# A change to a kernel

A Trainium2 kernel in raw Bass. Each change is traced through the code before it is run; then its result is given, and at the end why.

## The inputs

From the reference program:

~~~python
kernel_name = 'mk_conv_preact_d4_conv_nhwc128_r2_9071e2'
~~~

The reference program's inputs, by name, type and shape:

~~~text
x: float32 [16, 48, 48, 64]
L0_conv_Wf: float32 [64, 132]
L0_conv_bf: float32 [132]
L0_conv_k0: float32 [3, 3, 1, 64]
L0_conv_k1: float32 [5, 5, 1, 64]
L0_conv_k2: float32 [7, 7, 1, 64]
L0_conv_Wh: float32 [64, 64]
L0_conv_bh: float32 [64]
L0_conv_gamma: float32 [64]
L0_conv_beta: float32 [64]
L0_conv_Wp: float32 [64, 64]
L0_conv_bp: float32 [64]
L1_conv_ln_w: float32 [64]
L1_conv_ln_b: float32 [64]
L1_conv_w1: float32 [512, 64]
L1_conv_w2: float32 [64, 256]
L2_conv_A_kernel: float32 [64, 7, 7]
L2_conv_B_kernel: float32 [64, 7, 7]
L2_conv_gate_A_kernel: float32 [64, 7, 7]
L2_conv_gate_B_kernel: float32 [64, 7, 7]
L2_conv_W_out: float32 [64, 64]
L2_conv_b_out: float32 [64]
L3_conv_kernel: float32 [3, 3, 64, 64]
L3_conv_bias: float32 [64]
L3_conv_offset_w: float32 [3, 3, 64, 18]
L3_conv_offset_b: float32 [18]
~~~

## The kernel

This version passes the check below. Parts that the changes do not touch are left out, as marked.

~~~python
import concourse.bass as bass
from concourse import mybir
from collections import namedtuple
from contextlib import ExitStack
FP32 = mybir.dt.float32
BF16 = mybir.dt.bfloat16
I32 = mybir.dt.int32
U32 = mybir.dt.uint32
ALU = mybir.AluOpType
ACT = mybir.ActivationFunctionType
AX = mybir.AxisListType
B, H, W, C = 16, 48, 48, 64
HW = H * W
PITCH = W + 4
PP = PITCH + W
NR = H // 2
# ... lines 17 to 31 left out
class Link:
    def __init__(self, eng, sem, per):
        self.eng, self.sem, self.per, self.base, self.n = eng, sem, per, 0, 0
    def image(self, index, done=0):
        self.base, self.n = index * self.per, done
    def __call__(self, ins):
        self.n += 1
        ins.then_inc(self.sem, 1)
        self.eng.wait_ge(self.sem, self.base + self.n)
def halves(ap):
    return ap[0:W], ap[PITCH:PP]
def bc(ap, shape, axis):
    return ap.unsqueeze(axis).to_broadcast(shape)
def sems(nc, ctx, names):
    handles = [nc.alloc_semaphore(name=n) for n in names.split()]
    def give_back():
        nc.clear_and_free_semaphores(handles)
        nc.all_engine_barrier()
    ctx.callback(give_back)
    return namedtuple("Semaphores", names)(*handles)
class Tensors:
    def __init__(self, nc, ctx, ins, out):
        def sb(name, shape, dt=FP32):
            return ctx.enter_context(nc.sbuf_tensor(name, shape, dt))
# ... lines 56 to 84 left out
        self.apatch = sb("apatch", [PP, C, 4])
        self.gt = sb("gt", [C, B])
def apv(t, offset, dims):
    return bass.AP(t.tensor, t.offset + offset, dims)
def phase_prep(nc, T):
    I = T.ins
    with ExitStack() as ctx:
        def sb(name, shape, dt=FP32):
            return ctx.enter_context(nc.sbuf_tensor(name, shape, dt))
        S = sems(nc, ctx, "p_load p_taps p_const p_dve p_pe p_zero p_pad p_toep")
# ... lines 95 to 114 left out
        e2 = sb("e2", [128, 256])
# ... lines 116 to 121 left out
        psb = ctx.enter_context(nc.psum_tensor("psb", [128, 8, 128], BF16))
# ... lines 123 to 150 left out
        def _(sp):
# ... lines 152 to 159 left out
            for i in range(7):
                h = (i - 3) % H
                slot, par = ((h - (H - 4)) // 2) % (H // 2), h % 2
                for j in range(7):
                    p = par * PITCH + W - 1 - (j - 3) % W
                    src = I["L2_conv_A_kernel"][:, i, j:j + 1].rearrange("c j -> j c")
                    with nc.allow_non_contiguous_dma(reason="few weights"):
                        sp.dma_start(T.apatch[p:p + 1, :, slot], src).then_inc(S.p_load, 16)
# ... lines 168 to 184 left out
        def _(pool):
            nc.gpsimd.memset(T.apatch[:, :, :], 0.0)
# ... lines 187 to 211 left out
        def _(dve):
            link = Link(dve, S.p_dve, 0)
# ... lines 214 to 251 left out
            link(v.reciprocal(rc1[:, :], sc1[:, :]))
# ... lines 253 to 268 left out
            link(v.reciprocal(rc2[:, :], sc2[:, :]))
            link(v.tensor_scalar(w2s[:, :], w2s[:, :], rc2[:, 0:1], None, ALU.mult))
            quantise(w2s[:, :], e2[0:C, :], w2s[:, :])
# ... lines 272 to 278 left out
            for t in range(2):
                v.tensor_copy(T.wa[:, 128 * t:128 * t + 128], psb[0:C, t, :])
                v.tensor_copy(T.wb1[:, 128 * t:128 * t + 128], psb[:, 2 + t, :])
                v.tensor_copy(T.wb2[:, 128 * t:128 * t + 128], psb[0:C, 4 + t, :])
# ... lines 283 to 285 left out
        def _(pe):
# ... lines 287 to 290 left out
            for t in range(2):
                nc.tensor.transpose(psb[0:C, t, :], wab[:, t, :], T.identb[:, :])
                nc.tensor.transpose(psb[:, 2 + t, :], hm[:, t, :, :].rearrange("p a c -> p (a c)"), T.identb[:, :])
                nc.tensor.transpose(psb[0:C, 4 + t, :], parts[:, 2, t, :], T.identb[:, :])
# ... lines 295 to 297 left out
class GroupNorm:
    def __init__(self, nc, ctx, T, np_, tiles, tag, sq=None):
        def sb(name, shape):
            return ctx.enter_context(nc.sbuf_tensor(tag + name, shape, FP32))
        self.nc, self.T, self.np_, self.tiles = nc, T, np_, tiles
# ... lines 303 to 310 left out
        self.squared, self.reduced, self.summed, self.var, self.rstd = \
            [ctx.enter_context(nc.semaphore(tag + n)) for n in ("squared", "reduced", "summed", "var", "rstd")]
# ... lines 313 to 349 left out
def pair_dma(nc, eng, tile, dram, n, sem, load):
    for h, part in enumerate(halves(tile)):
        side = dram[bass.ds(n, 1), h, :, :, :].rearrange("a w r c -> (a w) r c")
        with nc.allow_non_contiguous_dma(reason="256-byte rows"):
            eng.dma_start(part, side).then_inc(sem, 16) if load else eng.dma_start(side, part).then_inc(sem, 16)
def phase_a(nc, T):
    xd = T.ins["x"].rearrange("b (r h) w c -> b h w r c", h=2)
    qd = T.q.rearrange("b (r h w) c -> b h w r c", h=2, w=W)
    with ExitStack() as ctx:
        def sb(name, shape, dt=FP32):
            return ctx.enter_context(nc.sbuf_tensor("a_" + name, shape, dt))
        QG, CG = 8, 6
        S = sems(nc, ctx, "a_x_in0 a_x_in1 a_x_used a_ones a_xn a_dve a_xt_full a_xt_free a_q_full a_c_full a_q_free a_c_free a_q_ready a_q_out0 a_q_out1")
# ... lines 363 to 374 left out
        def _(sp):
# ... lines 376 to 384 left out
            with sp.Fori(0, B // 2 - 1) as i:
# ... lines 386 to 393 left out
        def _(pool):
# ... lines 395 to 397 left out
            with pool.Fori(0, B) as n:
                gn.pool_rstd(pool, n)
        @block.scalar
        def _(act):
# ... lines 402 to 424 left out
            with act.Fori(0, B // 2 - 1) as i:
# ... lines 426 to 433 left out
        def _(dve):
            link = Link(dve, S.a_dve, 5)
# ... lines 436 to 447 left out
            def copies(n):
                for g in range(NR // CG):
                    dve.wait_ge(S.a_c_full, n * (NR // CG) + g + 1)
                    dst = T.R[:, :, bass.ds(n * NR + CG * g, CG)].rearrange("p c r -> p r c")
                    nc.vector.tensor_copy(dst, psc[g % 2][:, :, :]).then_inc(S.a_c_free, 1)
            normalise(0, 0, 0)
            with dve.Fori(0, B // 2 - 1) as i:
# ... lines 455 to 462 left out
        def _(pe):
            def image(n, u, ahead):
                pe.wait_ge(S.a_xn, n + 1)
                for g in range(NR // 4):
                    pe.wait_ge(S.a_xt_free, n * (NR // 4) + g + 1)
                    for k in range(4):
                        last = nc.tensor.transpose(pst[g % 2][:, k, :], xn[:, u, 4 * g + k, :], T.ident[0:PP, 0:PP])
                    last.then_inc(S.a_xt_full, 1)
                if ahead:
                    gn.pe_sum(pe, n + 1)
                pe.wait_ge(S.a_xt_free, (n + 1) * (NR // 4) + 2)
                for g in range(NR // QG):
                    pe.wait_ge(S.a_q_free, n * (NR // QG) + g + 1)
                    for k in range(QG):
                        last = nc.tensor.matmul(psq[g][:, k, :], xt[:, QG * g + k, :], T.wf[:, 0:C], start=True, stop=True)
                    last.then_inc(S.a_q_full, 1)
                for g in range(NR // CG):
                    pe.wait_ge(S.a_c_free, n * (NR // CG) + g + 1)
                    for k in range(CG):
                        nc.tensor.matmul(psc[g % 2][:, k, 0:C], xm[:, CG * g + k, :], T.wf[:, C:2 * C], start=True, stop=True)
                        last = nc.tensor.matmul(psc[g % 2][:, k, C:C + 4], xt[:, CG * g + k, :], T.wf[:, 2 * C:132], start=True, stop=True)
                    last.then_inc(S.a_c_full, 1)
            gn.pe_sum(pe, 0)
            with pe.Fori(0, B // 2 - 1) as i:
# ... lines 487 to 496 left out
def phase_b(nc, T):
    HALO = 2
    WB = NR + 2 * HALO
    NS = 4
    with ExitStack() as ctx:
        def sb(name, shape, dt=FP32):
            return ctx.enter_context(nc.sbuf_tensor("b_" + name, shape, dt))
        S = sems(nc, ctx, "b_zero b_in0 b_c0 b_c1 b_c2 b_g0 b_g1 b_g2 b_acc b_dve b_t_free b_mean b_ctx b_mir "
# ... lines 505 to 515 left out
        psg = ctx.enter_context(nc.psum_tensor("b_psg", [C, B], FP32))
        block = ctx.enter_context(nc.Block())
        mid = slice(HALO, HALO + NR)
        def steps(eng, body):
            for c in range(NS):
                body(c, c, (True, c >= 1, c >= 2))
            with eng.Fori(1, C // NS) as i:
                for k in range(NS):
                    body(NS * i + k, k, (True, True, True))
            for c in (C, C + 1):
                body(c, c % NS, (False, c == C, True))
        @block.sync
        def _(sp):
            def load(c, k):
                sp.wait_ge(S.b_t_free, c + 1)
                for hi in range(2):
                    src = bass.AP(T.zl0.tensor, T.zl0.offset + ORG + PITCH * (1 - hi) - (W - 1) + c * ZL0, [[1, W], [1, TL0]])
                    sp.dma_start(halves(tt[k])[hi][:, :], src).then_inc(t_in[k], 16)
            sp.wait_ge(S.b_zero, 2 + 3 * NS)
            with sp.Fori(0, C // NS) as i:
# ... lines 536 to 538 left out
        def _(pool):
# ... lines 540 to 543 left out
            with pool.Fori(0, C // 2) as i:
                for k in range(2):
                    c = 2 * i + k
                    pool.wait_ge(S.b_c0, c + 1)
                    src = T.R[:, bass.ds(c, 1), :].rearrange("p a (b r) -> p (a b) r", b=B)
                    nc.gpsimd.tensor_copy(b0[k][:, :, mid], src).then_inc(S.b_in0, 1)
        @block.tensor
        def _(pe):
# ... lines 552 to 556 left out
            def body(c, k, on):
                for l in range(3):
# ... lines 559 to 572 left out
                    if l == 2:
                        pe.wait_ge(S.b_acc, NS + ch)
                        nc.tensor.matmul(psm[:, :, :], T.mirror[:, :], b2[kk][:, :, mid], start=True, stop=True).then_inc(S.b_mir, 1)
# ... lines 576 to 580 left out
            with pe.Fori(1, C // NS) as i:
# ... lines 582 to 587 left out
            for b in range(B):
                last = nc.tensor.matmul(psg[:, b:b + 1], csum[:, :, b], T.onesp[:, 0:1], start=True, stop=True)
            last.then_inc(S.b_ctx, 1)
        @block.scalar
        def _(act):
            act.wait_ge(S.b_zero, 2 + 3 * NS)
            def body(c, k, on):
                for l in range(3):
# ... lines 596 to 600 left out
                    dst = ((b1[kk], b2[kk])[l][:, :, mid] if l < 2 else b3[kk % 2][:, :, :])
                    nc.scalar.activation(dst, ps[l][kk % 2][:, :, :], ACT.Gelu).then_inc((S.b_g0, S.b_g1, S.b_g2)[l], 1)
            steps(act, body)
            act.wait_ge(S.b_ctx, 1)
            nc.scalar.activation(T.gt[:, :], psg[:, :], ACT.Gelu, scale=2.0)
        @block.vector
        def _(dve):
            link = Link(dve, S.b_dve, 4)
            dve.sem_inc(S.b_acc, NS)
            def one(c, k):
                link.image(c)
                rc = T.R[:, bass.ds(c, 1), :].rearrange("p a (b r) -> p (a b) r", b=B)
                gate = [T.R[:, C + l, :].rearrange("p (b r) -> p b r", b=B) for l in range(3)]
                dve.wait_ge(S.b_g2, c + 1)
                nc.vector.tensor_reduce(csum[:, bass.ds(c, 1), :].rearrange("p a b -> p (a b)"), b3[k % 2][:, :, :], AX.X, ALU.add).then_inc(S.b_mean, 1)
                link(nc.vector.tensor_tensor(rc, b1[k][:, :, mid], gate[0], ALU.mult))
                dve.wait_ge(S.b_mir, c + 1)
                link(nc.vector.tensor_tensor(tmp[:, :, :], psm[:, :, :], gate[1], ALU.mult))
                link(nc.vector.tensor_tensor(rc, rc, tmp[:, :, :], ALU.add))
                link(nc.vector.tensor_tensor(tmp[:, :, :], b3[k % 2][:, :, :], gate[2], ALU.mult))
                nc.vector.tensor_tensor(rc, rc, tmp[:, :, :], ALU.add).then_inc(S.b_acc, 1)
            with dve.Fori(0, C // NS) as i:
                for k in range(NS):
                    one(NS * i + k, k)
def phase_c(nc, T):
# ... lines 626 to 629 left out
    with ExitStack() as ctx:
        def sb(name, shape, dt=FP32):
            return ctx.enter_context(nc.sbuf_tensor("c_" + name, shape, dt))
        S = sems(nc, ctx, "c_x_in0 c_x_in1 c_q_in0 c_q_in1 c_ones c_cs c_cs_used c_t_full c_t_free c_gw c_gwc c_gwr c_m_full c_m_free c_xo c_sq "
# ... lines 634 to 652 left out
        def _(sp):
# ... lines 654 to 663 left out
            with sp.Fori(1, B // 2) as i:
# ... lines 665 to 675 left out
        def _(pool):
# ... lines 677 to 680 left out
            def inputs(n):
                pool.wait_ge(S.c_cs_used, n + 1)
                src = T.R[:, :, bass.ds(n * NR, NR)].rearrange("p c r -> p r c")
# ... lines 684 to 689 left out
            with pool.Fori(0, B // 2 - 1) as i:
# ... lines 691 to 697 left out
        def _(pe):
# ... lines 699 to 732 left out
            with pe.Fori(0, B // 2 - 1) as i:
# ... lines 734 to 740 left out
        def _(act):
            act.sem_inc(S.c_t_free, 2)
            act.wait_ge(S.c_ones, 1)
            def first(n, u, turn):
                nc.scalar.activation(gw[0:C, 0:1], T.gt[:, bass.ds(n, 1)], ACT.Copy).then_inc(S.c_gwc, 1)
# ... lines 746 to 757 left out
            with act.Fori(0, B // 2 - 1) as i:
# ... lines 759 to 765 left out
        def _(dve):
            v = nc.vector
            link = Link(dve, S.c_dve, 4)
# ... lines 769 to 800 left out
            with dve.Fori(0, B // 2 - 1) as i:
# ... lines 802 to 812 left out
def phase_l1(nc, T):
    sd, od = (t.rearrange("b (j p) c -> b p j c", p=128) for t in (T.x1, T.x2))
    with ExitStack() as ctx:
        def sb(name, shape, dt=FP32):
            return ctx.enter_context(nc.sbuf_tensor("l_" + name, shape, dt))
        S = sems(nc, ctx, "l_in0 l_in1 l_dve l_xn l_sqh l_var l_rstd l_hq l_ht_full l_tr_free l_tr_full l_ab_full l_relu l_fs l_gs l_g "
# ... lines 819 to 821 left out
        F = 4 * C
# ... lines 823 to 829 left out
        eg = sb("eg", [128, J, F])
# ... lines 831 to 846 left out
        def _(sp):
            def load(n, u):
                with nc.allow_non_contiguous_dma(reason="256-byte rows"):
                    sp.dma_start(xs[:, u, :, :], sd[bass.ds(n, 1), :, :, :].rearrange("a p j c -> (a p) j c")).then_inc(lin[u], 16)
            def store(n, u):
                sp.wait_ge(S.l_x2, n + 1)
                with nc.allow_non_contiguous_dma(reason="256-byte rows"):
                    sp.dma_start(od[bass.ds(n, 1), :, :, :].rearrange("a p j c -> (a p) j c"), xs[:, u, :, :]).then_inc(lout[u], 16)
            load(0, 0)
            load(1, 1)
            with sp.Fori(1, B // 2) as i:
# ... lines 858 to 866 left out
        def _(pool):
            with pool.Fori(0, B) as n:
# ... lines 869 to 872 left out
        def _(pe):
# ... lines 874 to 880 left out
            def image(n, u, ahead):
                for j in range(J):
                    if j % 6 == 0:
                        pe.wait_ge(S.l_tr_free, n * NT + j // 6 + 3)
                    pe.wait_ge(S.l_g, n * J + j + 1)
                    p = pab[j % 3]
                    nc.tensor.matmul(p[:, 0, :], ht[0:C, j, :], T.wa[:, :], start=True, stop=True)
                    nc.tensor.matmul(p[:, 1, :], ht[:, j, :], T.wb1[:, :], start=True, stop=False)
                    nc.tensor.matmul(p[:, 1, :], ht[0:C, j, :], T.wb2[:, :], start=False, stop=True).then_inc(S.l_ab_full, 1)
                if ahead:
                    gn.pe_sum(pe, n + 1)
                pe.wait_ge(S.l_gq, 2 * n + 2)
                for k in range(J // 3):
                    pe.wait_ge(S.l_tr_free, n * NT + J // 6 + k + 1)
                    for t in range(6):
                        last = nc.tensor.transpose(ptr[(u * NT + J // 6 + k) % 2][:, t, :], gq[:, 3 * k + t // 2, 128 * (t % 2):128 * (t % 2) + 128], T.identb[:, :])
                    last.then_inc(S.l_tr_full, 1)
                for k in range(J // 6):
                    pe.wait_ge(S.l_tr_free, n * NT + J // 6 + 2 * k + 4)
                    pe.wait_ge(S.l_o_free, n * (J // 6) + k + 1)
                    for t in range(6):
                        for m in range(6):
                            last = nc.tensor.matmul(pso[(u * (J // 6) + k) % 2][:, t, :], gt[:, 6 * k + t, m % 2, :], T.w2q[:, m // 2, m % 2, :],
                                                    start=(m == 0), stop=(m == 5))
                    last.then_inc(S.l_o_full, 1)
                if ahead:
                    h_transposes(n + 1, 1 - u)
            gn.pe_sum(pe, 0)
            h_transposes(0, 0)
            with pe.Fori(0, B // 2 - 1) as i:
# ... lines 911 to 915 left out
        def _(act):
# ... lines 917 to 924 left out
            def image(n, i, u, ahead):
                for j in range(J):
                    act.wait_ge(S.l_ab_full, n * J + j + 1)
                    act.wait_ge(S.l_g, n * J + j + 1)
                    nc.scalar.activation(ra[:, j % 3, :], pab[j % 3][:, 0, :], ACT.Relu).then_inc(S.l_relu, 1)
                if ahead:
                    act.wait_ge(lin[1 - u], 16 * (i + 1 + u))
                    gn.act_square(act, xs[:, 1 - u, :, :], n + 1)
                act.wait_ge(S.l_fs, n + 1)
                for j in range(J):
                    if ahead and j == 6:
                        square_h(n + 1)
                    last = nc.scalar.activation(g[:, j, :], g[:, j, :], ACT.Copy, scale=fs[:, j:j + 1])
                    if j in (J // 2 - 1, J - 1):
                        last.then_inc(S.l_gs, 1)
                for k in range(J // 3):
                    act.wait_ge(S.l_tr_full, n * NT + J // 6 + k + 1)
                    nc.scalar.activation(gt[:, 3 * k:3 * k + 3, :, :].rearrange("p j a t -> p (j a) t"), ptr[(u * NT + J // 6 + k) % 2][:, :, :], ACT.Copy).then_inc(S.l_tr_free, 1)
                if ahead:
                    h_out(n + 1, 1 - u)
# ... lines 945 to 948 left out
            with act.Fori(0, B // 2 - 1) as i:
# ... lines 950 to 954 left out
        def _(dve):
            v = nc.vector
            link = Link(dve, S.l_dve, 22)
            glink = Link(dve, S.l_gl, 10)
# ... lines 959 to 985 left out
            def h_of(n):
# ... lines 987 to 993 left out
                link(v.reciprocal(fs[:, :], am[:, :]))
# ... lines 995 to 1003 left out
            def g_scale(n):
# ... lines 1005 to 1008 left out
                glink(v.reciprocal(fs[:, :], so[:, :]))
                v.tensor_tensor(fs[:, :], fs[:, :], sx2[:, :], ALU.mult).then_inc(S.l_fs, 1)
            def g_quantised(n):
                for half in range(2):
                    part = slice(J // 2 * half, J // 2 * (half + 1))
                    dve.wait_ge(S.l_gs, 2 * n + half + 1)
                    quantise(glink, g[:, part, :], eg[:, part, :], gq[:, part, :], S.l_gq)
# ... lines 1016 to 1021 left out
            def image(n, i, u, ahead):
                g_of(n)
                if ahead:
                    sums(n + 1, i + u, 1 - u)
                g_scale(n)
                if ahead:
                    normalise(n + 1, 1 - u)
                g_quantised(n)
                if ahead:
                    h_of(n + 1)
                result(n, u)
            sums(0, 0, 0)
            normalise(0, 0)
            h_of(0)
            with dve.Fori(0, B // 2 - 1) as i:
                for u in range(2):
                    image(2 * i + u, i, u, True)
            image(B - 2, B // 2 - 1, 0, True)
            image(B - 1, B // 2 - 1, 1, False)
def phase_d0(nc, T):
    sd = T.x2.rearrange("b (r h w) c -> b h w r c", h=2, w=W)
    with ExitStack() as ctx:
        def sb(name, shape, dt=FP32):
            return ctx.enter_context(nc.sbuf_tensor("n_" + name, shape, dt))
        S = sems(nc, ctx, "n_in0 n_in1 n_used n_zero n_dve n_scaled n_done")
        x_in = (S.n_in0, S.n_in1)
        gn = GroupNorm(nc, ctx, T, PP, NR, "n_gn_")
        xs = sb("xs", [PP, 2, NR, C])
        xa = sb("xa", [PP, 2, NR, C])
        block = ctx.enter_context(nc.Block())
        @block.sync
        def _(sp):
            sp.wait_ge(S.n_zero, 1)
            with sp.Fori(0, B // 2) as i:
                for u in range(2):
                    sp.wait_ge(S.n_used, 2 * i + u + 1)
                    pair_dma(nc, sp, xs[:, u, :, :], sd, 2 * i + u, x_in[u], True)
        @block.gpsimd
        def _(pool):
            nc.gpsimd.memset(xs[:, :, :, :], 0.0).then_inc(S.n_zero, 1)
            with pool.Fori(0, B) as n:
                gn.pool_rstd(pool, n)
        @block.scalar
        def _(act):
            with act.Fori(0, B // 2) as i:
                for u in range(2):
                    act.wait_ge(x_in[u], 32 * (i + 1))
                    gn.act_square(act, xs[:, u, :, :], 2 * i + u)
        @block.vector
        def _(dve):
            link = Link(dve, S.n_dve, 4)
            dve.sem_inc(gn.reduced, 1)
            dve.sem_inc(S.n_used, 2)
            def sums(n, i, u):
                dve.wait_ge(x_in[u], 32 * (i + 1))
                gn.dve_sums(dve, xs[:, u, :, :], n)
            def image(n, i, u, ahead):
                if ahead:
                    sums(n + 1, i + u, 1 - u)
                link.image(n, 3)
                gn.dve_scale(dve, link, n)
                nc.vector.tensor_tensor(xa[:, u, :, :], xs[:, u, :, :], gn.rows(gn.a), ALU.mult).then_inc(S.n_used, 1)
                if ahead:
                    link.image(n + 1)
                    gn.dve_var(dve, link, n + 1)
                dve.wait_ge(S.n_used, n + 3)
                dst = T.R[:, 0:C, bass.ds(n * NR, NR)].rearrange("p c r -> p r c")
                nc.vector.tensor_tensor(dst, xa[:, u, :, :], gn.rows(gn.d), ALU.add).then_inc(S.n_done, 1)
                dve.wait_ge(S.n_done, n + 1)
            link.image(0)
            sums(0, 0, 0)
            gn.dve_var(dve, link, 0)
            with dve.Fori(0, B // 2 - 1) as i:
                for u in range(2):
                    image(2 * i + u, i, u, True)
            image(B - 2, B // 2 - 1, 0, True)
            image(B - 1, B // 2 - 1, 1, False)
        @block.tensor
        def _(pe):
            with pe.Fori(0, B) as n:
                gn.pe_sum(pe, n)
def phase_d(nc, T):
    HL, HRT = 2, 4
    WD = NR + HL + HRT
    AR = 4
# ... lines 1107 to 1113 stand in the diff
        eg = [sb(f"eg{k}", [PP, B, NR]) for k in range(2)]
# ... lines 1115 to 1122 stand in the diff
        psg = [ctx.enter_context(nc.psum_tensor(f"d_psg{k}", [PP, B, NR], FP32)) for k in range(2)]
        psa = [ctx.enter_context(nc.psum_tensor(f"d_psa{k}", [PP, B, AR], FP32)) for k in range(2)]
        block = ctx.enter_context(nc.Block())
        @block.sync
        def _(sp):
            sp.wait_ge(S.d_zero, 2)
            with sp.Fori(0, C // 2) as i:
                for k in range(2):
                    c = 2 * i + k
                    sp.wait_ge(S.d_t_used, c + 1)
                    for hi in range(2):
                        for ver, w0, nw in ((0, 3, W - 6), (1, 0, 3), (2, W - 3, 3)):
                            src = bass.AP(T.zl2.tensor, T.zl2.offset + c * (3 * ZL2) + ver * ZL2 + ORG + PITCH * (1 - hi) - (W - 1) + w0,
                                          [[1, nw], [1, TL2]])
                            dst = halves(tt[k])[hi][w0:w0 + nw, :, :].rearrange("p s t -> p (s t)")
                            sp.dma_start(dst, src).then_inc(t_in[k], 16)
        @block.gpsimd
        def _(pool):
            for k in range(2):
                nc.gpsimd.memset(tt[k][:, :, :], 0.0).then_inc(S.d_zero, 1)
            with pool.Fori(0, C // 2) as i:
                for k in range(2):
                    c = 2 * i + k
                    pool.wait_ge(S.d_t_used, c + 1)
                    src = T.R[:, bass.ds(c, 1), :].rearrange("p a (b r) -> p (a b) r", b=B)
                    nc.gpsimd.tensor_copy(st[k][:, :, HL:HL + NR], src)
                    nc.gpsimd.tensor_copy(st[k][:, :, 0:HL], src[:, :, NR - HL:NR])
                    nc.gpsimd.tensor_copy(st[k][:, :, HL + NR:WD], src[:, :, 0:HRT]).then_inc(S.d_st, 1)
        @block.tensor
        def _(pe):
            pe.sem_inc(S.d_t_used, 2)
            with pe.Fori(0, C // 2) as i:
                for k in range(2):
                    c = 2 * i + k
                    pe.wait_ge(t_in[k], 96 * (i + 1))
                    pe.wait_ge(S.d_st, c + 1)
                    pe.wait_ge(S.d_ps_free, c + 1)
                    for s, ps, r0, nr in ((1, psg, 0, NR), (2, psa, NR - 2, AR), (0, psb, 0, NR)):
                        last = conv_mms(nc, ps[k][:, :, :], lambda off: toeplitz(tt[k][:, s, :], 4 - 2 * off),
                                        lambda off: st[k][:, :, HL + r0 + off:HL + r0 + off + nr], 2)
                        if s:
                            last.then_inc(S.d_conv, 1)
# ... lines 1165 to 1227 stand in the diff
    x3t = T.x3.rearrange("b (j p) c -> b p j c", p=128)
    outd = T.out.rearrange("b h w c -> b (h w) c").rearrange("b (j p) c -> b p j c", p=128)
    tab = [t.rearrange("(y x) k -> x y k", y=H + 1) for t in T.table]
    KK, PAD = 9, W
    NI = J * KK * 2
    NBUF = 2
    with ExitStack() as ctx:
        def sb(name, shape, dt=FP32):
            return ctx.enter_context(nc.sbuf_tensor("e_" + name, shape, dt))
        S = sems(nc, ctx, "e_x2_in e_x3_out e_xr_in e_table e_out e_zero e_dve e_hs e_hs_used e_t_full e_t_free e_m_full e_x3 e_xn "
                          "e_idx e_idx_used e_w e_iota e_sv e_m_free "
                          "e_add e_sum e_g0a e_g0b e_g1a e_g1b e_vw e_v_full e_v_free e_o_full e_o_free e_ot e_xdup e_grid e_sp_go e_pool_go")
        gin = ((S.e_g0a, S.e_g0b), (S.e_g1a, S.e_g1b))
        PARTS = ((0, 4), (4, KK))
        xs = T.R[:, C:C + 4, :].rearrange("p a n -> p (a n)").rearrange("p (r c) -> p r c", c=C)
        hs = sb("hs", [PP, NR, C + 1])
        xn = sb("xn", [PP, NR, 2, C])
        gn = GroupNorm(nc, ctx, T, PP, NR, "e_gn_", sq=xn[:, :, 1, :])
        ht = sb("ht", [C + 1, NR, PP])
        xlr = sb("xlr", [128, PAD + HW + PAD])
        xc = sb("xc", [C + 1, PAD + HW + PAD])
        grid = sb("grid", [128, J, KK, 2])
        ti = sb("ti", [128, J], I32)
        pos = sb("pos", [128, J, KK, 2])
        tf = pos.rearrange("p j k t -> p (j k t)")
        fl = sb("fl", [128, J, KK, 2])
        wf = sb("wf", [128, J, KK, 2])
        wm = pos
        cw = sb("cw", [128, 2, J, KK, 4])
        idf = sb("idf", [128, J, KK])
        idx = sb("idx", [128, 2, J * KK], U32)
        gb = [sb(f"gb{k}", [128, KK * 4, C]) for k in range(NBUF)]
        vw = sb("vw", [128, 4, KK, C])
        sm = sb("sm", [128, KK, C])
        vt = sb("vt", [128, 4, 128])
        vt5 = sb("vt5", [C + 1, 128])
        xr = sb("xr", [128, J, C])
        psx = [ctx.enter_context(nc.psum_tensor(f"e_psx{k}", [128, 512], FP32)) for k in range(2)]
        psv = [ctx.enter_context(nc.psum_tensor(f"e_psv{k}", [128, 4, 128], FP32)) for k in range(2)]
        psw = ctx.enter_context(nc.psum_tensor("e_psw", [128, 2, 128], FP32))
        pso = [ctx.enter_context(nc.psum_tensor(f"e_pso{k}", [128, 6, C], FP32)) for k in range(2)]
        block = ctx.enter_context(nc.Block())
        GT, GM = NR // 4, NR // 8
        XG = 2 * GT + GM + 1
        @block.sync
        def _(sp):
            def first(n, nu):
                pair_dma(nc, sp, xs[:, :, :], x2d, n, S.e_x2_in, True)
                sp.wait_ge(S.e_x3, n + 1)
                sp.sem_inc(S.e_sp_go, 1)
                pair_dma(nc, sp, xs[:, :, :], x3d, n, S.e_x3_out, False)
                sp.wait_ge(S.e_xn, n + 1)
                sp.sem_inc(S.e_sp_go, 1)
                for dy in range(2):
                    for dx in range(2):
                        for h, part in enumerate(halves(xn)):
                            y0 = h - dy + 1
                            dst = tab[nu][1 - dx:1 - dx + W, y0:y0 + 2 * NR - 1:2, (2 * dy + dx) * C:(2 * dy + dx + 1) * C]
                            with nc.allow_non_contiguous_dma(reason="256-byte rows"):
                                sp.dma_start(dst, part[:, :, 0, :]).then_inc(S.e_table, 16)
                sp.wait_ge(S.e_x3_out, 32 * (n + 1))
                sp.sem_inc(S.e_sp_go, 1)
                sp.wait_ge(S.e_table, 128 * (n + 1))
                sp.sem_inc(S.e_sp_go, 1)
                sp.sem_inc(S.e_sv, 1)
            def second(n):
                sp.wait_ge(S.e_ot, n + 1)
                sp.sem_inc(S.e_sp_go, 1)
                with nc.allow_non_contiguous_dma(reason="256-byte rows"):
                    sp.dma_start(outd[bass.ds(n, 1), :, :, :].rearrange("a p j c -> (a p) j c"), xr[:, :, :]).then_inc(S.e_out, 16)
            def residual(n):
                with nc.allow_non_contiguous_dma(reason="256-byte rows"):
                    sp.dma_start(xr[:, :, :], x3t[bass.ds(n, 1), :, :, :].rearrange("a p j c -> (a p) j c")).then_inc(S.e_xr_in, 16)
            sp.sem_inc(S.e_sv, 1)
            sp.wait_ge(S.e_zero, 1)
            def image(n, nu):
                first(n + 1, 1 - nu)
                second(n)
                sp.wait_ge(S.e_out, 16 * (n + 1))
                sp.sem_inc(S.e_sp_go, 1)
                residual(n + 1)
            first(0, 0)
            residual(0)
            with sp.Fori(0, B // 2 - 1) as i:
# ... lines 1312 to 1317 left out
        def _(pool):
# ... lines 1319 to 1328 left out
            def image(n, nu, ahead):
                pool.wait_ge(S.e_idx, n + 1)
                pool.wait_ge(S.e_sv, n + 2)
                pool.sem_inc(S.e_pool_go, 1)
                for j in range(J):
                    k = j % NBUF
                    for part, (q0, q1) in enumerate(PARTS):
                        pool.wait_ge(S.e_vw, 2 * (n * J + j) + 1 + part)
                        pool.sem_inc(S.e_pool_go, 1)
                        for q in range(q0, q1):
                            off = bass.IndirectOffsetOnAxis(ap=idx[:, nu, j * KK + q:j * KK + q + 1], axis=0)
                            nc.gpsimd.indirect_dma_start(gb[k][:, 4 * q:4 * q + 4, :].rearrange("p a c -> p (a c)"), None, T.table[nu], off)\
                                .then_inc(gin[k][part], 16)
                    if ahead and j == 5:
                        gn.pool_rstd(pool, n + 1)
            gn.pool_rstd(pool, 0)
            with pool.Fori(0, B // 2 - 1) as i:
# ... lines 1346 to 1350 left out
        def _(pe):
# ... lines 1352 to 1396 left out
            def image(n, nu, ahead):
                for j in range(J):
                    k = j % 2
                    pe.wait_ge(S.e_sum, n * J + j + 1)
                    pe.wait_ge(S.e_v_free, n * J + j + 1)
                    for q in range(5):
                        nq = min(2, KK - 2 * q)
                        dst = psv[k][:, q, :] if q < 4 else psw[0:C, k, :]
                        last = nc.tensor.transpose(dst, sm[:, 2 * q:2 * q + nq, :].rearrange("p a c -> p (a c)"), T.ident[:, :])
                    last.then_inc(S.e_v_full, 1)
                    if ahead:
                        piece(n + 1, j)
                    pe.wait_ge(S.e_v_free, n * J + j + 3)
                    if j % 6 == 0:
                        pe.wait_ge(S.e_o_free, n * (J // 6) + j // 6 + 1)
                    o = pso[(3 * nu + j // 6) % 2][:, j % 6, :]
                    for q in range(4):
                        nc.tensor.matmul(o, vt[:, q, :], T.wk[:, q, :], start=(q == 0), stop=False)
                    last = nc.tensor.matmul(o, vt5[:, :], T.wk5[:, :], start=False, stop=True)
                    if j % 6 == 5:
                        last.then_inc(S.e_o_full, 1)
            for j in range(J):
                piece(0, j)
            with pe.Fori(0, B // 2 - 1) as i:
# ... lines 1421 to 1425 left out
        def _(act):
# ... lines 1427 to 1429 left out
            def piece(n, j):
                if j == 0:
                    act.wait_ge(S.e_hs_used, n + 1)
                    src = T.R[:, 0:C, bass.ds(n * NR, NR)].rearrange("p c r -> p r c")
# ... lines 1434 to 1447 left out
                if j == 7:
                    for g in range(GT):
                        x = GT + GM + g
                        act.wait_ge(S.e_t_full, n * XG + x + 1)
                        for h in range(2):
                            def at(t, p0, shift, w0, w1):
# ... lines 1454 to 1457 left out
                            nc.scalar.activation(at(xc, 0, 0, 0, W), got(0, 0, W), ACT.Copy)
                            nc.scalar.activation(at(xlr, 0, 1, 0, W - 1), got(0, 0, W - 1), ACT.Copy)
                            last = nc.scalar.activation(at(xlr, C, -1, 1, W), got(C, 1, W), ACT.Copy)
# ... lines 1461 to 1463 left out
            def image(n, nu, ahead):
                for j in range(J):
                    k = j % 2
                    act.wait_ge(S.e_v_full, n * J + j + 3)
                    nc.scalar.activation(vt[:, :, :], psv[k][:, :, :], ACT.Copy)
                    nc.scalar.activation(vt5[0:C, :], psw[0:C, k, :], ACT.Copy).then_inc(S.e_v_free, 1)
                    if ahead:
                        piece(n + 1, j)
            for j in range(J):
                piece(0, j)
            with act.Fori(0, B // 2 - 1) as i:
# ... lines 1475 to 1479 left out
        def _(dve):
            v = nc.vector
            link = Link(dve, S.e_grid, 0)
# ... lines 1483 to 1497 left out
            link = Link(dve, S.e_dve, 18)
# ... lines 1499 to 1543 left out
            def image(n, nu, ahead):
                for j in range(J):
                    k = j % NBUF
                    for part, (k0, k1) in enumerate(PARTS):
                        dve.wait_ge(gin[k][part], (n * (J // NBUF) + j // NBUF + 1) * (k1 - k0) * 16)
                        w = cw[:, nu, j, k0:k1, :]
                        dst = vw[:, :, k0:k1, :].rearrange("p a k c -> p k a c")
                        v.tensor_tensor(dst, gb[k][:, 4 * k0:4 * k1, :].rearrange("p (k a) c -> p k a c", a=4),
                                        bc(w, [128, k1 - k0, 4, C], 3), ALU.mult).then_inc(S.e_vw, 1)
                    dve.wait_ge(S.e_vw, 2 * (n * J + j + NBUF + 1))
                    v.tensor_tensor(vw[:, 0:2, :, :], vw[:, 0:2, :, :], vw[:, 2:4, :, :], ALU.add).then_inc(S.e_add, 1)
                    dve.wait_ge(S.e_v_full, n * J + j + 2)
                    dve.wait_ge(S.e_add, n * J + j + 1)
                    v.tensor_tensor(sm[:, :, :], vw[:, 0, :, :], vw[:, 1, :, :], ALU.add).then_inc(S.e_sum, 1)
                    dve.wait_ge(S.e_sum, n * J + j + 1)
                    if j % 6 == 0 and j:
                        result(n, nu, j // 6 - 1)
                    if ahead:
                        piece(n + 1, 1 - nu, j)
                result(n, nu, J // 6 - 1)
                dve.sem_inc(S.e_ot, 1)
# ... lines 1565 to 1573 left out
            with dve.Fori(0, B // 2 - 1) as i:
# ... lines 1575 to 1578 left out
def build(nc, ins, out):
    with ExitStack() as ctx:
        T = Tensors(nc, ctx, ins, out)
        phase_prep(nc, T)
        with nc.sbuf_tensor("region", [PP, C + 4, B * NR], FP32) as region:
            T.R = region
# ... lines 1585 to 1610 left out
~~~

## The check

Each version is built for the chip and then run in the instruction-level simulator with its race detector on. The run must end, and the outputs must be finite and agree with the reference within bounds. A version can fail by a data race, a semaphore race, a deadlock, NaN or inf, wrong values, a read of memory that it has not written, or a refusal by the build. The simulator fills memory that was never written with NaN and refuses most reads of bytes that still belong to an earlier tile.

## Change 1, to the kernel above

~~~diff
--- before.py
+++ after.py
@@ -1107,7 +1107,7 @@
     with ExitStack() as ctx:
         def sb(name, shape, dt=FP32):
             return ctx.enter_context(nc.sbuf_tensor("d_" + name, shape, dt))
-        S = sems(nc, ctx, "d_zero d_t_in0 d_t_in1 d_t_used d_st d_conv d_ps_free d_e d_bt d_sp d_dve d_at d_ea d_h d_abs d_exp d_exp2")
+        S = sems(nc, ctx, "d_zero d_t_in0 d_t_in1 d_t_used d_st d_conv d_ps_free d_e d_bt d_sp d_dve d_dve2 d_at d_ea d_h d_abs d_exp d_exp2")
         t_in = (S.d_t_in0, S.d_t_in1)
         tt = [sb(f"t{k}", [PP, 3, ND2 * PITCH]) for k in range(2)]
         st = [sb(f"st{k}", [PP, B, WD]) for k in range(2)]
@@ -1115,8 +1115,8 @@
         ea = [sb(f"ea{k}", [PP, B, AR]) for k in range(2)]
         bt = [sb(f"bt{k}", [PP, B, NR]) for k in range(2)]
         ab = [sb(f"ab{k}", [PP, B, NR]) for k in range(2)]
-        at = sb("at", [PP, B, AR])
-        e2 = sb("e2", [PP, B, AR])
+        at = [sb(f"at{k}", [PP, B, AR]) for k in range(2)]
+        e2 = [sb(f"e2{k}", [PP, B, AR]) for k in range(2)]
         zz = sb("zz", [PP, B, AR])
         c1 = sb("c1", [PP, B, AR])
         psb = [ctx.enter_context(nc.psum_tensor(f"d_psb{k}", [PP, B, NR], FP32)) for k in range(2)]
@@ -1165,63 +1165,74 @@
                     last.then_inc(S.d_conv, 1)
                     pe.wait_ge(S.d_conv, 3 * (c + 1))
                     pe.sem_inc(S.d_t_used, 1)
+        def steps(eng, gates, scan):
+            gates(0, 0)
+            with eng.Fori(0, C // 2 - 1) as i:
+                for k in range(2):
+                    gates(2 * i + k + 1, 1 - k)
+                    scan(2 * i + k, k)
+            gates(C - 1, 1)
+            scan(C - 2, 0)
+            scan(C - 1, 1)
         @block.scalar
         def _(act):
-            with act.Fori(0, C // 2) as i:
-                for k in range(2):
-                    c = 2 * i + k
-                    act.wait_ge(S.d_conv, 3 * c + 1)
-                    act.wait_ge(S.d_h, c + 1)
-                    nc.scalar.activation(eg[k][:, :, :], psg[k][:, :, :], ACT.Exp, scale=-1.0).then_inc(S.d_e, 1)
-                    act.wait_ge(S.d_conv, 3 * c + 2)
-                    nc.scalar.activation(ea[k][:, :, :], psa[k][:, :, :], ACT.Exp, scale=-1.0).then_inc(S.d_e, 1)
-                    act.wait_ge(S.d_at, c + 1)
-                    nc.scalar.activation(e2[:, :, :], at[:, :, :], ACT.Exp, scale=-1.0).then_inc(S.d_ea, 1)
-                    act.wait_ge(S.d_bt, c + 1)
-                    nc.scalar.activation(ab[k][:, :, :], bt[k][:, :, :], ACT.Abs).then_inc(S.d_abs, 1)
-                    act.wait_ge(S.d_abs, c + 1)
-                    nc.scalar.activation(ab[k][:, :, :], ab[k][:, :, :], ACT.Exp, scale=-1.0).then_inc(S.d_exp, 1)
-                    act.wait_ge(S.d_exp, c + 1)
-                    nc.scalar.activation(ab[k][:, :, :], ab[k][:, :, :], ACT.Ln, bias=1.0).then_inc(S.d_sp, 1)
+            def gates(c, k):
+                act.wait_ge(S.d_conv, 3 * c + 1)
+                act.wait_ge(S.d_h, c + 1)
+                nc.scalar.activation(eg[k][:, :, :], psg[k][:, :, :], ACT.Exp, scale=-1.0).then_inc(S.d_e, 1)
+                act.wait_ge(S.d_conv, 3 * c + 2)
+                nc.scalar.activation(ea[k][:, :, :], psa[k][:, :, :], ACT.Exp, scale=-1.0).then_inc(S.d_e, 1)
+            def scan(c, k):
+                act.wait_ge(S.d_at, c + 1)
+                nc.scalar.activation(e2[k][:, :, :], at[k][:, :, :], ACT.Exp, scale=-1.0).then_inc(S.d_ea, 1)
+                act.wait_ge(S.d_bt, c + 1)
+                nc.scalar.activation(ab[k][:, :, :], bt[k][:, :, :], ACT.Abs).then_inc(S.d_abs, 1)
+                act.wait_ge(S.d_abs, c + 1)
+                nc.scalar.activation(ab[k][:, :, :], ab[k][:, :, :], ACT.Exp, scale=-1.0).then_inc(S.d_exp, 1)
+                act.wait_ge(S.d_exp, c + 1)
+                nc.scalar.activation(ab[k][:, :, :], ab[k][:, :, :], ACT.Ln, bias=1.0).then_inc(S.d_sp, 1)
+            steps(act, gates, scan)
         @block.vector
         def _(dve):
             v = nc.vector
-            link = Link(dve, S.d_dve, 16)
+            link = Link(dve, S.d_dve, 4)
+            slink = Link(dve, S.d_dve2, 12)
             dve.sem_inc(S.d_ps_free, 2)
             dve.sem_inc(S.d_h, 2)
-            with dve.Fori(0, C // 2) as i:
-                for k in range(2):
-                    c = 2 * i + k
-                    link.image(c)
-                    dve.wait_ge(S.d_e, 2 * c + 2)
-                    link(v.tensor_scalar(ea[k][:, :, :], ea[k][:, :, :], 1.0, None, ALU.add))
-                    link(v.reciprocal(ea[k][:, :, :], ea[k][:, :, :]))
-                    ap = T.apatch[:, bass.ds(c, 1), :].to_broadcast([PP, B, AR])
-                    v.tensor_tensor(at[:, :, :], ea[k][:, :, :], ap, ALU.mult).then_inc(S.d_at, 1)
-                    link(v.tensor_scalar(eg[k][:, :, :], eg[k][:, :, :], 1.0, None, ALU.add))
-                    link(v.reciprocal(eg[k][:, :, :], eg[k][:, :, :]))
-                    dve.wait_ge(S.d_conv, 3 * c + 3)
-                    v.tensor_tensor(bt[k][:, :, :], psb[k][:, :, :], eg[k][:, :, :], ALU.mult).then_inc(S.d_bt, 1)
-                    dve.wait_ge(S.d_bt, c + 1)
-                    dve.sem_inc(S.d_ps_free, 1)
-                    dve.wait_ge(S.d_ea, c + 1)
-                    link(v.tensor_scalar(e2[:, :, :], e2[:, :, :], 1.0, None, ALU.add))
-                    link(v.reciprocal(zz[:, :, :], e2[:, :, :]))
-                    link(v.tensor_scalar(c1[:, :, :], zz[:, :, :], -1.0, 1.0, ALU.mult, ALU.add))
-                    link(v.scalar_tensor_tensor(zz[:, :, :], c1[:, :, :], 1.0, zz[:, :, :], ALU.add, ALU.mult))
-                    link(v.tensor_tensor(c1[:, :, :], c1[:, :, :], c1[:, :, :], ALU.mult))
-                    link(v.scalar_tensor_tensor(zz[:, :, :], c1[:, :, :], 1.0, zz[:, :, :], ALU.add, ALU.mult))
-                    link(v.tensor_tensor(c1[:, :, :], c1[:, :, :], c1[:, :, :], ALU.mult))
-                    link(v.scalar_tensor_tensor(zz[:, :, :], c1[:, :, :], 1.0, zz[:, :, :], ALU.add, ALU.mult))
-                    dve.wait_ge(S.d_sp, c + 1)
-                    link(v.scalar_tensor_tensor(bt[k][:, :, :], bt[k][:, :, :], 0.0, ab[k][:, :, :], ALU.max, ALU.add))
-                    link(v.tensor_scalar(bt[k][:, :, :], bt[k][:, :, :], 1e-6, None, ALU.add))
-                    rc = T.R[:, bass.ds(c, 1), :].rearrange("p a (b r) -> p (a b) r", b=B)
-                    mid = slice(AR - 2, NR - 2)
-                    v.tensor_scalar(rc[:, :, mid], bt[k][:, :, mid], 255.0 / 256.0, None, ALU.mult)
-                    link(v.tensor_tensor(rc[:, :, 0:2], bt[k][:, :, 0:2], zz[:, :, 2:4], ALU.mult))
-                    link(v.tensor_tensor(rc[:, :, NR - 2:NR], bt[k][:, :, NR - 2:NR], zz[:, :, 0:2], ALU.mult))
-                    dve.sem_inc(S.d_h, 1)
+            def gates(c, k):
+                link.image(c)
+                dve.wait_ge(S.d_e, 2 * c + 2)
+                link(v.tensor_scalar(ea[k][:, :, :], ea[k][:, :, :], 1.0, None, ALU.add))
+                link(v.reciprocal(ea[k][:, :, :], ea[k][:, :, :]))
+                ap = T.apatch[:, bass.ds(c, 1), :].to_broadcast([PP, B, AR])
+                v.tensor_tensor(at[k][:, :, :], ea[k][:, :, :], ap, ALU.mult).then_inc(S.d_at, 1)
+                link(v.tensor_scalar(eg[k][:, :, :], eg[k][:, :, :], 1.0, None, ALU.add))
+                link(v.reciprocal(eg[k][:, :, :], eg[k][:, :, :]))
+                dve.wait_ge(S.d_conv, 3 * c + 3)
+                v.tensor_tensor(bt[k][:, :, :], psb[k][:, :, :], eg[k][:, :, :], ALU.mult).then_inc(S.d_bt, 1)
+                dve.wait_ge(S.d_bt, c + 1)
+                dve.sem_inc(S.d_ps_free, 1)
+            def scan(c, k):
+                slink.image(c)
+                dve.wait_ge(S.d_ea, c + 1)
+                slink(v.tensor_scalar(e2[k][:, :, :], e2[k][:, :, :], 1.0, None, ALU.add))
+                slink(v.reciprocal(zz[:, :, :], e2[k][:, :, :]))
+                slink(v.tensor_scalar(c1[:, :, :], zz[:, :, :], -1.0, 1.0, ALU.mult, ALU.add))
+                slink(v.scalar_tensor_tensor(zz[:, :, :], c1[:, :, :], 1.0, zz[:, :, :], ALU.add, ALU.mult))
+                slink(v.tensor_tensor(c1[:, :, :], c1[:, :, :], c1[:, :, :], ALU.mult))
+                slink(v.scalar_tensor_tensor(zz[:, :, :], c1[:, :, :], 1.0, zz[:, :, :], ALU.add, ALU.mult))
+                slink(v.tensor_tensor(c1[:, :, :], c1[:, :, :], c1[:, :, :], ALU.mult))
+                slink(v.scalar_tensor_tensor(zz[:, :, :], c1[:, :, :], 1.0, zz[:, :, :], ALU.add, ALU.mult))
+                dve.wait_ge(S.d_sp, c + 1)
+                slink(v.scalar_tensor_tensor(bt[k][:, :, :], bt[k][:, :, :], 0.0, ab[k][:, :, :], ALU.max, ALU.add))
+                slink(v.tensor_scalar(bt[k][:, :, :], bt[k][:, :, :], 1e-6, None, ALU.add))
+                rc = T.R[:, bass.ds(c, 1), :].rearrange("p a (b r) -> p (a b) r", b=B)
+                mid = slice(AR - 2, NR - 2)
+                v.tensor_scalar(rc[:, :, mid], bt[k][:, :, mid], 255.0 / 256.0, None, ALU.mult)
+                slink(v.tensor_tensor(rc[:, :, 0:2], bt[k][:, :, 0:2], zz[:, :, 2:4], ALU.mult))
+                slink(v.tensor_tensor(rc[:, :, NR - 2:NR], bt[k][:, :, NR - 2:NR], zz[:, :, 0:2], ALU.mult))
+                dve.sem_inc(S.d_h, 1)
+            steps(dve, gates, scan)
 def phase_e(nc, T):
     x2d = T.x2.rearrange("b (r h w) c -> b h w r c", h=2, w=W)
     x3d = T.x3.rearrange("b (r h w) c -> b h w r c", h=2, w=W)
~~~

### Trace

1. Hunks in order.
   - Semaphores: `d_dve2` is added to phase_d's list.
   - Buffers: `at` and `e2` become pairs `at[k]`, `e2[k]`, each [PP, B, AR] FP32. `zz` and `c1` stay single.
   - New `steps(eng, gates, scan)`: scan of channel c now follows gates of channel c+1.
   - ACT: body split. Gates waits on `d_conv`, `d_h` and increments `d_e`. Scan waits on `d_at`, `d_bt` and increments `d_ea`, `d_abs`, `d_exp`, `d_sp`.
   - DVE: body split. Gates uses `link` (per 4); scan uses `slink` (per 12) on `d_dve2`. `d_ps_free` rises in gates, `d_h` in scan.

2. Space and names. One tile is 16·4·4 = 256 bytes per partition, so growth is 512 bytes; no sum is needed. The names become `d_at0`, `d_at1`, `d_e20`, `d_e21`, distinct from `d_ea0` and `d_eg0`. The phase lists 18 semaphores in place of 17, and `sems` frees them at the end. The Trainium skill's overview gives 256 per core.

3. Loop coverage. `gates(0, 0)` comes first. The Fori runs i = 0..30.
   - i=0: gates(1,1), scan(0,0), gates(2,0), scan(1,1).
   - i=15: gates(31,1), scan(30,0), gates(32,0), scan(31,1).
   - i=30: gates(61,1), scan(60,0), gates(62,0), scan(61,1).
   - Tail: gates(63,1), scan(62,0), scan(63,1).

   Every channel 0..63 gets each half once, and the buffer is always c mod 2, matching PE's `ps[k]` with c = 2i+k.

4. Link counts. Gates has link calls on ea add, ea reciprocal, eg add, eg reciprocal: 4, equal to the constant. Scan has e2 add, zz reciprocal, c1, zz, c1, zz, c1, zz (8), bt max-add, bt +1e-6 (10), and two rc edges (12), equal to the constant. Gates(5) starts at base 20 after five groups of four; scan(4) starts at 48 after four groups of twelve. Each increment is waited before the next on that semaphore, so interleaving the two links mixes nothing.

5. Can the engines block one another?
   - ACT gates(0) and (1) need `d_h` 1 and 2, given by `dve.sem_inc(S.d_h, 2)`. PE channels 0 and 1 need `d_ps_free` 1 and 2, also given.
   - DVE gates(0) needs `d_e` 2 and `d_conv` 3, then raises `d_ps_free` to 3. Gates(1) needs `d_e` 4, which ACT issues before scan(0).
   - ACT scan(0) needs `d_at` 1 and `d_bt` 1, both from DVE gates(0). DVE scan(0) then gets `d_ea` 1 and `d_sp` 1 and raises `d_h` to 3.
   - ACT gates(2) waits for exactly `d_h` 3. DVE gates(2) waits for `d_e` 6 from it. ACT has already issued scan(0), so no cycle appears.
   - Middle, c=32: ACT needs `d_h` 33, met after scan(30), which precedes gates(32) on DVE. Last: gates(63) needs `d_h` 64 = 2+62, met after scan(61); scans 62 and 63 need only their own gates.

   PE reaches channel 63 with `d_ps_free` 64 after gates(61). The order closes.

6. Is `at[k]` overwritten early? DVE gates(c+2) writes `at[k]` that ACT scan(c) reads. Between them stands DVE scan(c) with `dve.wait_ge(S.d_ea, c + 1)`, and `d_ea` rises on completion of that read. For c=0, gates(2) comes after `d_ea` 1. In the other direction, gates(1) may write `at[1]` while ACT reads `at[0]`; the buffers differ, which is what the doubling provides.

7. `e2[k]`: ACT scan(c+2) writes it after `d_at` reaches c+3. That increment is in DVE gates(c+2), after scan(c), whose reciprocal of `e2[k]` was waited through slink. The in-place add is linked too. `zz` and `c1` are touched only inside DVE scan; the last reads of `zz` are the two slinked rc multiplies. The single copies hold.

8. `ea[k]`, `eg[k]`: ACT gates(c+2) rewrites both after `d_h` c+3. That `sem_inc` is a sequencer operation, so does it prove the reads are complete? The at multiply (reads `ea`) is proved by `d_ea` c+1, since ACT had to see `d_at` c+1. The bt multiply (reads `eg`) is proved by `dve.wait_ge(S.d_bt, c + 1)`. Both waits precede the `d_h` increment.

9. `bt[k]`, `ab[k]`: DVE gates(c+2) writes `bt[k]`. ACT's Abs read of it ended before `d_sp` c+1, awaited in scan(c). DVE's own reads in scan(c) include the unlinked middle `tensor_scalar`; two slinked multiplies follow it in the strict FIFO with completion waits. Gates(c+2) also passes four links before its bt write, so this is well separated. `ab[k]` is rewritten by ACT scan(c+2) after `d_at` c+3, beyond the slinked bt max-add that read it. The ACT chain Abs, Exp, Ln retains its waits on `d_abs` and `d_exp`.

10. PSUM reuse. PE channel c+2 needs `d_ps_free` c+3, raised in gates(c) after `d_e` 2c+2 (both ACT reads complete) and after `d_bt` c+1 (psb read complete). New overlap: ACT gates(1) may read `psg[1]` or `psa[1]` while DVE reads `psb[0]`; formerly ACT was held by `d_bt` before moving on. The PSUM page of the Trainium skill makes two readers in one bank and quadrant a collision, so do they share a bank? psb and psg take 16·24·4 = 1536 bytes each; two such tensors cannot share a 2048-byte bank. psa takes 256 bytes and could fit in the remainder if the allocator packed. Six tensors fill at most six of the eight banks when each has its own. With packing from byte 0, `psb1` would run from 1536 to 3072 across a bank edge, which a matmul output may not do, so the working layout points to bank-sized placement. The allocator is not printed, so a small doubt remains.

11. Can a wait be met by the wrong increment now that producers run ahead? `d_e` may reach 4 while DVE waits for 2; all its increments come from ACT in order. `d_at` and `d_bt` may be one channel ahead of ACT's wait; all come from DVE. `d_ea`, `d_sp` come from ACT alone. The PSUM page calls the ScalarE and VectorE queues strict FIFO, and the increments ride on engine instructions. A value of c+1 therefore includes channel c's increment. `d_h` and `d_ps_free` each have one incrementing engine.

12. T.R. Scan(c) writes column c while Pool may be reading columns c+1 to c+3. Column c itself was copied to `st[k]` before `d_st` c+1, on which PE's conv depends, and conv precedes bt, which precedes scan. Different columns are disjoint bytes. `apatch` is indexed by c = 0..63, filled in phase_prep, and only read here. The constant-index calls in the tail take Python integers in `bass.ds`, as phase_d0's `image(B - 2, ...)` does. All operands keep their shapes, and both new pairs are in SBUF.

13. Weighing. No fault was found in coverage, counts, progress or buffer reuse. The riskiest new access is DVE gates(c+2) writing `at[k]` against ACT's read in scan(c), closed by `dve.wait_ge(S.d_ea, c + 1)` in the intervening scan. The residual doubt is the new ACT and DVE PSUM overlap, which rests on bank placement. The forecast is that the version passes.

Verdict before the run: it passes the check (chance of passing: 91 in 100).

### Result

The version passed the check.

## Why change 1 passed

A near version failed with a data race:

~~~text
RaceCondition: Single-core race (core 0)
READ(d_e2) without proper synchronization with prior op WRITE(d_e2) which is Activation instruction #1934, but this READ is only synchronized with Activation instructions through #1930.
Prior Instruction I-6485 : ACT Activation wait:S[d_at]>=64 out=[dt.float32@d_e2_set:[[64, 100], [1, 64]]] in=[dt.float32@d_at1_set:[[64, 100], [1, 64]], 0, -1, 0] func=ActivationFunctionType.Exp  update:S[d_ea]++1
[cut]
~~~

From that version to this one:

~~~diff
--- before.py
+++ after.py
@@ -1117,5 +1117,5 @@
         ab = [sb(f"ab{k}", [PP, B, NR]) for k in range(2)]
         at = [sb(f"at{k}", [PP, B, AR]) for k in range(2)]
-        e2 = sb("e2", [PP, B, AR])
+        e2 = [sb(f"e2{k}", [PP, B, AR]) for k in range(2)]
         zz = sb("zz", [PP, B, AR])
         c1 = sb("c1", [PP, B, AR])
@@ -1185,5 +1185,5 @@
             def scan(c, k):
                 act.wait_ge(S.d_at, c + 1)
-                nc.scalar.activation(e2[:, :, :], at[k][:, :, :], ACT.Exp, scale=-1.0).then_inc(S.d_ea, 1)
+                nc.scalar.activation(e2[k][:, :, :], at[k][:, :, :], ACT.Exp, scale=-1.0).then_inc(S.d_ea, 1)
                 act.wait_ge(S.d_bt, c + 1)
                 nc.scalar.activation(ab[k][:, :, :], bt[k][:, :, :], ACT.Abs).then_inc(S.d_abs, 1)
@@ -1216,6 +1216,6 @@
                 slink.image(c)
                 dve.wait_ge(S.d_ea, c + 1)
-                slink(v.tensor_scalar(e2[:, :, :], e2[:, :, :], 1.0, None, ALU.add))
-                slink(v.reciprocal(zz[:, :, :], e2[:, :, :]))
+                slink(v.tensor_scalar(e2[k][:, :, :], e2[k][:, :, :], 1.0, None, ALU.add))
+                slink(v.reciprocal(zz[:, :, :], e2[k][:, :, :]))
                 slink(v.tensor_scalar(c1[:, :, :], zz[:, :, :], -1.0, 1.0, ALU.mult, ALU.add))
                 slink(v.scalar_tensor_tensor(zz[:, :, :], c1[:, :, :], 1.0, zz[:, :, :], ALU.add, ALU.mult))
~~~

The one-channel lookahead breaks most easily at the end of `steps`, where `scan(C - 2, 0)` and `scan(C - 1, 1)` stand with no `gates` between them.

Inside the loop, ACT issues `gates(c + 2)` before `scan(c + 1)`. It therefore waits for `d_h` c+3, which DVE raises only after `scan(c)`. That would protect even a single `e2`.

In the tail nothing plays that part. ACT `scan(63)` waits for `d_at` 64, which DVE raised in `gates(63)`, before its own `scan(62)`. `d_bt` 64 is raised there too. ACT may thus write `e2` for channel 63 while DVE still uses channel 62's.

The near version shows this. The prior instruction is the Exp with `wait:S[d_at]>=64`, reading `d_at1` and writing the single `d_e2`. The unordered reader is likely one of DVE `scan(62)`'s two readers of `e2`, covered only by `d_ea` 63; the message does not print it.

`e2 = [sb(f"e2{k}", ...)]` sends channel 63 to `e2[1]` and 62 to `e2[0]`. The next writer of the same copy is `scan(c + 2)`, whose `d_at` c+3 comes after DVE `scan(c)`. The rule comes from the code and the message: a wait covers only what its producer had finished, or had itself waited for, when it incremented.

The trace in hindsight. The forecast was right. Step 7 decided it: it traced `e2[k]` from DVE `scan(c)` through `gates(c + 2)` to ACT `scan(c + 2)`, which holds up to channel 63. It did not say that only the tail needs the second copy, and step 13 ranked `at[k]` as riskiest.

Step 12 is false in "Pool may be reading columns c+1 to c+3". During DVE `scan(c)`, `gates(c + 1)` is done, so Pool has finished column c+1. `d_ps_free` is c+4, PE can finish channel c+3, `d_t_used` reaches c+6, and Pool can be at c+2 to c+5. The columns are still disjoint from c.

Step 10 rested partly on a guess about PSUM placement. The pass settles that doubt for the checker only; a chip was not run.

To carry over. When a loop is skewed so that one half runs a channel ahead, check each single buffer in the drained tail, where the gating half no longer stands between two trailing halves. A wait such as `d_at` may already be satisfied there before the other engine has used the previous channel's data.
